# A change to a kernel

A Trainium2 kernel in raw Bass. Each change is traced through the code before it is run; then its result is given, and at the end why.

## The inputs

From the reference program:

~~~python
kernel_name = 'mk_flamingo_gated_d1_seqx_r4_5f5b74'
~~~

The reference program's inputs, by name, type and shape:

~~~text
x: float32 [4, 512, 512]
ctx_2048: float32 [4, 1024, 512]
g_xattn: float32 [1]
g_ffn: float32 [1]
L0_xattn_Wq: float32 [512, 512]
L0_xattn_bq: float32 [512]
L0_xattn_Wkv: float32 [512, 1024]
L0_xattn_bkv: float32 [1024]
L0_xattn_Wp: float32 [512, 512]
L0_xattn_bp: float32 [512]
L0_ffn_w1: float32 [2048, 512]
L0_ffn_b1: float32 [2048]
L0_ffn_ln_g: float32 [2048]
L0_ffn_ln_b: float32 [2048]
L0_ffn_w2: float32 [512, 2048]
L0_ffn_b2: float32 [512]
~~~

## The kernel

This version passes the check below. Parts that the changes do not touch are left out, as marked.

~~~python
from contextlib import ExitStack
import numpy as np
import concourse.bass as bass
from concourse import mybir
F32 = mybir.dt.float32
BF16 = mybir.dt.bfloat16
FP16 = mybir.dt.float16
ALU = mybir.AluOpType
ACT = mybir.ActivationFunctionType
AX_X = mybir.AxisListType.X
RADD = bass.bass_isa.ReduceOp.add
RMAX = bass.bass_isa.ReduceOp.max
P = 128
C = 512
CT = C // P
H = 16
D = C // H
ROWS = 4 * 512
KEYS = 4 * 1024
QT = ROWS // P
KT = KEYS // P
INNER = 2048
IT = INNER // P
EPS = 1e-5
QK_SCALE = float(np.float32(1.0) / np.float32(np.sqrt(D)))
ROUND = 1.5 * 2.0 ** 23
UP16 = 1024.0
UP16S = 1536.0
UNITS = H * QT
CHUNK = 1024
NCH = KEYS // CHUNK
STEPS = UNITS * NCH
BLK = CHUNK // P
def ds(start, size):
    return bass.ds(start, size)
def after(eng, sem, value):
    if not isinstance(value, int) or value > 0:
        eng.wait_ge(sem, value)
def pipelined(eng, total, unroll, lag, step):
    edge = -(-lag // unroll)
    for r in range(edge):
        for s in range(unroll):
            step(r * unroll + s, s)
    with eng.Fori(edge * unroll, total - unroll + 1, unroll) as g:
        for s in range(unroll):
            step(g + s, s)
    for r in range(edge):
        for s in range(unroll):
            step(total + r * unroll + s, s)
def live(g, total):
    return not isinstance(g, int) or 0 <= g < total
def unit_of(g):
    return g >> 2 if isinstance(g, int) else (g >> 2) & (UNITS - 1)
def heads(ap):
    return ap.rearrange("p (h d) -> p h d", d=D)
def per_head(ap):
    return ap.unsqueeze(2).to_broadcast([P, H, D])
class Core:
    def __init__(self, nc, stack, stage):
        self.nc, self.stack, self.stage = nc, stack, stage
    def sb(self, name, shape, dt):
        return self.stack.enter_context(self.nc.sbuf_tensor(f"{self.stage}_{name}", shape, dt))
    def ps(self, name, shape, dt):
        return self.stack.enter_context(self.nc.psum_tensor(f"{self.stage}_{name}", shape, dt))
    def sem(self, name):
        return self.stack.enter_context(self.nc.semaphore(f"{self.stage}_{name}"))
def keep_alloc(c):
    return {
        "ident32": c.sb("ident32", [P, P], F32),
        "identb": c.sb("identb", [P, P], BF16),
# ... lines 71 to 79 left out
def project_queries(nc, t, kept, next_loads):
    with ExitStack() as stack:
# ... lines 82 to 89 left out
        q_int = [c.sb(f"q_int{i}", [P, C], BF16) for i in range(2)]
        q_stage = c.sb("q_stage", [P, H // 4, ROWS], BF16)
        small = c.sb("small", [P, 3, H], F32)
        stats = c.sb("stats", [P, 6], F32)
        mv = c.sb("mv", [P, 2, 2], F32)
        sd = c.sb("sd", [P, 2], F32)
        rstd = c.sb("rstd", [P, 2], F32)
        eps = c.sb("eps", [P, 1], F32)
        w_in = [[c.sb(f"w{w}_in{i}", [P, C], F32) for i in range(2)] for w in (1, 2)]
        w_abs = [c.sb(f"w_abs{i}", [P, C], BF16) for i in range(2)]
        sums = c.sb("sums", [P, 2, QT], F32)
        total = c.sb("total", [P, 2], F32)
        total_all = c.sb("total_all", [P, 2], F32)
        ps_in = [c.ps(f"ps_in{i}", [P, CT, P], F32) for i in range(2)]
        ps_q = [c.ps(f"ps_q{i}", [P, C], F32) for i in range(2)]
        ps_t = [c.ps(f"ps_t{i}", [P, CT, P], BF16) for i in range(2)]
        q_weights_in = c.sem("q_weights_in")
        x_loaded = [c.sem(f"x_loaded{i}") for i in range(2)]
        w_loaded = [c.sem(f"w_loaded{i}") for i in range(2)]
        w_summed = c.sem("w_summed")
        q_stored = c.sem("q_stored")
        const = c.sem("const")
        ident_math = c.sem("ident_math")
        stats_ready = c.sem("stats_ready")
        rstd_ready = c.sem("rstd_ready")
        var_ready = c.sem("var_ready")
        sd_ready = c.sem("sd_ready")
        xn_ready = c.sem("xn_ready")
        x_turned = c.sem("x_turned")
        x_kept = c.sem("x_kept")
        q_ready = c.sem("q_ready")
        q_math = c.sem("q_math")
        qint_ready = c.sem("qint_ready")
        q_turned = c.sem("q_turned")
        q_kept = c.sem("q_kept")
        total_ready = c.sem("total_ready")
        total_all_ready = c.sem("total_all_ready")
        w_math = c.sem("w_math")
        x_tiles = t["x"].rearrange("b (i p) c -> p (b i) c", p=P)
        w_pieces = [t["L0_ffn_w1"].rearrange("(i p) c -> p i c", p=P),
                    t["L0_ffn_w2"].rearrange("o (j c) -> (o j) c", c=C).rearrange("(i p) c -> p i c", p=P)]
        QPER = 6
        with nc.Block() as block:
            @block.sync
            def _(sp):
                for i in range(2):
                    sp.dma_start(x_in[i][:, :], x_tiles[:, i, :]).then_inc(x_loaded[i], 16)
                sp.dma_start(wq[:, :, :], t["L0_xattn_Wq"].rearrange("(k p) n -> p k n", p=P)).then_inc(q_weights_in, 16)
                sp.dma_start(bq[:, :], t["L0_xattn_bq"].partition_broadcast(P)).then_inc(q_weights_in, 16)
                for i in range(2):
                    for w in range(2):
                        sp.dma_start(w_in[w][i][:, :], w_pieces[w][:, i, :]).then_inc(w_loaded[i], 16)
                with sp.Fori(2, QT - 1, 2) as g:
                    for s in range(2):
                        sp.wait_ge(xn_ready, g + (s - 1))
                        sp.dma_start(x_in[s][:, :], x_tiles[:, ds(g + s, 1), :]).then_inc(x_loaded[s], 16)
                        sp.wait_ge(w_summed, 2 * (g + (s - 1)))
                        for w in range(2):
                            sp.dma_start(w_in[w][s][:, :], w_pieces[w][:, ds(g + s, 1), :]).then_inc(w_loaded[s], 16)
                for buffer, source, sem in next_loads:
                    sp.dma_start(buffer, source).then_inc(sem, 16)
                sp.wait_ge(q_stored, 16 * 4 * (H // 4))
            @block.tensor
            def _(pe):
                pe.wait_ge(const, 1)
                pe.wait_ge(q_weights_in, 32)
                def step(g, s):
                    if live(g - 1, QT):
                        r = (s - 1) % 2
                        after(pe, xn_ready, g)
                        after(pe, x_kept, g - 2)
                        for k in range(CT):
                            last = pe.transpose(ps_in[r][:, k, :], norm[r][:, k * P:(k + 1) * P], kept["ident32"][:, :])
                        last.then_inc(x_turned, 1)
                    if live(g - 2, QT):
                        after(pe, x_kept, g - 1)
                        after(pe, q_math, QPER * (g - 4) + 1)
                        for k in range(CT):
                            last = pe.matmul(ps_q[s][:, :], inT[s][:, k, :], wq[:, k, :], start=(k == 0), stop=(k == CT - 1))
                        last.then_inc(q_ready, 1)
                    if live(g - 4, QT):
                        after(pe, qint_ready, g - 3)
                        after(pe, q_kept, g - 5)
                        for k in range(CT):
                            last = pe.transpose(ps_t[s][:, k, :], q_int[s][:, k * P:(k + 1) * P], kept["identb"][:, :])
                        last.then_inc(q_turned, 1)
                pipelined(pe, QT, 2, 6, step)
            @block.scalar
            def _(act):
                act.wait_ge(const, 2)
                def step(g, s):
                    if live(g, QT):
                        after(act, var_ready, g + 1)
                        after(act, xn_ready, g - 1)
                        act.activation(sd[:, s:s + 1], mv[:, s, 1:2], ACT.Sqrt, bias=eps[:, 0:1]).then_inc(sd_ready, 1)
                    if live(g, QT):
                        act.wait_ge(w_loaded[s], 16 * (g - s) + 32)
                        after(act, w_summed, 2 * g)
                    if live(g - 1, QT):
                        r = (s - 1) % 2
                        after(act, x_turned, g)
                        after(act, q_ready, g - 2)
                        act.copy(inT[r][:, :, :], ps_in[r][:, :, :]).then_inc(x_kept, 1)
                    if live(g, QT):
                        for w in range(2):
                            act.activation(w_abs[w][:, :], w_in[w][s][:, :], ACT.Abs,
                                           accum_out=sums[:, w, ds(g, 1)]).then_inc(w_summed, 1)
                    if live(g - 5, QT):
                        r = (s - 5) % 2
                        after(act, q_turned, g - 4)
                        act.copy(q_stage[:, :, ds((g - 5) * P, P)], ps_t[r][:, 0:CT, :]).then_inc(q_kept, 1)
                pipelined(act, QT, 2, 6, step)
            @block.gpsimd
            def _(pool):
                pool.memset(kept["ident32"][:, :], 0.0).then_inc(ident_math, 1)
                pool.wait_ge(ident_math, 1)
                pool.affine_select(out=kept["ident32"][:, :], in_=kept["ident32"][:, :], compare_op=ALU.not_equal,
                                   fill=1.0, base=0, pattern=[[-1, P]], channel_multiplier=1).then_inc(ident_math, 1)
                pool.wait_ge(ident_math, 2)
                pool.tensor_copy(kept["identb"][:, :], kept["ident32"][:, :])
                pool.tensor_copy(kept["ident16"][:, :], kept["ident32"][:, :]).then_inc(const, 1)
                for i in range(4):
                    pool.wait_ge(q_kept, (i + 1) * QT // 4)
                    part = slice(i * ROWS // 4, (i + 1) * ROWS // 4)
                    for g in range(H // 4):
                        pool.dma_start(t["q_ints"][4 * g:4 * g + 4, :, part].rearrange("h d r -> (h d) r"),
                                       q_stage[:, g, part]).then_inc(q_stored, 16)
                pool.wait_ge(total_ready, 1)
                pool.partition_all_reduce(total_all[:, :], total[:, :], P, RADD).then_inc(total_all_ready, 1)
            @block.vector
            def _(dve):
                dve.wait_ge(const, 1)
                dve.memset(eps[:, :], EPS).then_inc(const, 1)
                sq_tiles = kept["sq"][:, :].rearrange("p (h i) -> p h i", i=QT)
                def step(g, s):
                    if live(g, QT):
                        dve.wait_ge(x_loaded[s], 8 * (g - s) + 16)
                        after(dve, var_ready, g)
                        after(dve, xn_ready, g - 1)
                        dve.bn_stats(stats[:, :], x_in[s][:, :]).then_inc(stats_ready, 1)
                    if live(g - 1, QT):
                        after(dve, sd_ready, g)
# ... lines 232 to 234 left out
                    if live(g, QT):
                        if isinstance(g, int) and g == 0:
                            dve.wait_ge(stats_ready, 1)
                        dve.bn_aggr(mv[:, s, :], stats[:, :]).then_inc(var_ready, 1)
# ... lines 239 to 275 left out
def tiles_and_pieces(t):
    return (t["ctx_2048"].rearrange("b (i p) c -> p (b i) c", p=P),
            t["L0_ffn_w1"].rearrange("(i p) c -> p i c", p=P),
            t["L0_ffn_w2"].rearrange("(i p) (j c) -> p i j c", p=P, c=C))
def project_keys_values(nc, t, kept, wkv, bkv, weights_in, ctx_in, ctx_loaded, w_in, w_loaded):
    with ExitStack() as stack:
# ... lines 282 to 294 left out
        GRP = 8
# ... lines 296 to 326 left out
        UNROLL = 8
        NPER = 9
        with nc.Block() as block:
            @block.sync
            def _(sp):
                def step(g, s):
                    if live(g, KT) and live(g - 2, KT):
                        after(sp, ctx_turned, g - 1)
                        sp.dma_start(ctx_in[s % 2][:, :], ctx_tiles[:, ds(g, 1), :]).then_inc(ctx_loaded[s % 2], 16)
                        piece = w2_pieces[:, ds((g - s) >> 3, 1), s // 2, :] if s % 2 else w1_pieces[:, ds(g >> 1, 1), :]
                        after(sp, tern_ready, g - 1)
                        sp.dma_start(w_in[s % 2][:, :], piece).then_inc(w_loaded[s % 2], 16)
                    if s % 2 and live(g - 4, KT):
                        after(sp, parts_kept, 2 * (g - 3))
                        sp.dma_start(t["k_parts"][:, :, ds((g - 5) * P, 2 * P)].rearrange("h p r -> p h r"),
                                     k_stage[(s - 4) % 4 // 2][:, :, :]).then_inc(k_stored[(s - 4) % 4 // 2], 16)
                pipelined(sp, KT, UNROLL, 5, step)
                for i in range(KT // GRP):
                    sp.wait_ge(v_int_ready, (i + 1) * GRP)
                    sp.dma_start(t["v_ints"][:, :, i * GRP * D:(i + 1) * GRP * D].rearrange("h p k -> p h k"),
                                 v_int[i % 2][:, :, :, :].rearrange("p h k d -> p h (k d)")).then_inc(v_stored[i % 2], 16)
                for i in range(2):
                    sp.wait_ge(k_stored[i], 16 * KT // 4)
                    sp.wait_ge(v_stored[i], 16 * KT // GRP // 2)
            @block.tensor
            def _(pe):
                pe.wait_ge(weights_in, 32)
                def step(g, s):
                    if live(g, KT):
                        pe.wait_ge(ctx_loaded[s % 2], 8 * (g - s % 2) + 16)
                        after(pe, ctx_kept, g - 1)
                        for k in range(CT):
                            last = pe.transpose(ps_in[s % 2][:, k, :], ctx_in[s % 2][:, k * P:(k + 1) * P], kept["ident32"][:, :])
                        last.then_inc(ctx_turned, 1)
                    if live(g - 2, KT):
                        after(pe, tern_ready, g - 1)
                        after(pe, w_kept, g - 3)
                        for k in range(CT):
                            last = pe.transpose(ps_w[s % 2][:, k, :], tern[s % 2][:, k * P:(k + 1) * P], kept["identb"][:, :])
                        last.then_inc(w_turned, 1)
                    if live(g - 1, KT):
                        r = (s - 1) % 2
                        after(pe, ctx_kept, g)
                        after(pe, kv_math, NPER * (g - 2) + 1 if live(g - 2, KT) else 0)
                        for k in range(CT):
                            last = pe.matmul(ps_k[:, :], inT[r][:, k, :], wkv[:, k, 0:C], start=(k == 0), stop=(k == CT - 1))
                        last.then_inc(k_ready, 1)
                        after(pe, kv_math, NPER * (g - 2) + 4 if live(g - 2, KT) else 0)
                        for k in range(CT):
                            last = pe.matmul(ps_v[:, :], inT[r][:, k, :], wkv[:, k, C:2 * C], start=(k == 0), stop=(k == CT - 1))
                        last.then_inc(v_ready, 1)
                    if live(g - 3, KT):
                        r = (s - 3) % 2
                        after(pe, parts_ready, g - 2)
                        for half in range(2):
                            after(pe, parts_kept, 2 * (g - 4) + half + 1 if live(g - 4, KT) else 0)
                            for h in range(half * H // 2, (half + 1) * H // 2):
                                last = pe.transpose(ps_t[half][0:3 * D, h % (H // 2), :],
                                                    parts[r][:, h, :, :].rearrange("p a d -> p (a d)"), kept["identb"][:, :])
                            last.then_inc(parts_turned, 1)
                pipelined(pe, KT, UNROLL, 4, step)
            @block.scalar
            def _(act):
                def step(g, s):
                    if live(g, KT):
                        after(act, ctx_turned, g + 1)
                        after(act, v_ready, g - 1)
                        act.copy(inT[s % 2][:, :, :], ps_in[s % 2][:, :, :]).then_inc(ctx_kept, 1)
                    if live(g - 4, KT):
                        r = (s - 4) % 4
                        if r % 2 == 0 and live(g - 8, KT):
                            after(act, k_stored[r // 2], 4 * (g - r) - 16)
                        for half in range(2):
                            after(act, parts_turned, 2 * (g - 4) + half + 1)
                            act.copy(k_stage[r // 2][:, half * H // 2:(half + 1) * H // 2, (r % 2) * P:(r % 2 + 1) * P],
                                     ps_t[half][0:3 * D, :, :]).then_inc(parts_kept, 1)
                    if live(g - 2, KT):
                        r = (s - 2) % UNROLL
                        after(act, w_turned, g - 1)
                        if r % 2:
                            act.copy(kept["w2T"][:, r // 2 * CT:(r // 2 + 1) * CT, ds((g - 2 - r) * (P // UNROLL), P)],
                                     ps_w[s % 2][:, :, :]).then_inc(w_kept, 1)
                        else:
                            act.copy(kept["w1T"][:, :, ds((g - 2) * (P // 2), P)], ps_w[s % 2][:, :, :]).then_inc(w_kept, 1)
                    if live(g - 2, KT):
                        r = (s - 2) % 2
                        after(act, kv_math, NPER * (g - 1))
                        after(act, parts_turned, 2 * (g - 3) if live(g - 3, KT) else 0)
                        act.copy(parts[r][:, :, 0, :], heads(kq[r][:, :])).then_inc(hi_ready, 1)
                        after(act, rest_ready, g - 1)
                        act.copy(parts[r][:, :, 1, :], heads(rest[r][:, :])).then_inc(mid_ready, 1)
                pipelined(act, KT, UNROLL, 4, step)
            @block.gpsimd
            def _(pool):
                def step(g, s):
                    if live(g - 2, KT):
                        r = (s - 2) % 2
                        after(pool, hi_ready, g - 1)
                        after(pool, parts_ready, g - 3)
                        pool.tensor_tensor(heads(rest[r][:, :]), heads(kq[r][:, :]), parts[r][:, :, 0, :],
                                           ALU.subtract).then_inc(rest_ready, 1)
                        after(pool, mid_ready, g - 1)
                        pool.tensor_tensor(parts[r][:, :, 2, :], heads(rest[r][:, :]), parts[r][:, :, 1, :],
                                           ALU.subtract).then_inc(parts_ready, 1)
                pipelined(pool, KT, UNROLL, 4, step)
                pool.wait_ge(v_mag, 1)
                pool.partition_all_reduce(v_top[:, :], v_max[:, :], P, RMAX).then_inc(v_max_all, 1)
                pool.wait_ge(v_math, 3)
                for i in range(KT // GRP // 2, KT // GRP):
                    block_ = v_raw[:, i * GRP:(i + 1) * GRP, :]
                    pool.tensor_tensor(block_, block_, v_inv[:, :].unsqueeze(1).to_broadcast([P, GRP, C]), ALU.mult).then_inc(v_norm, 1)
# ... lines 438 to 498 left out
def attend(nc, t, kept, o_sum, den):
    with ExitStack() as stack:
# ... lines 501 to 534 left out
        PER_HEAD = QT * NCH
        X_LAG, T_LAG, E_LAG, V_LAG, O_LAG = 1, 7, 8, 9, 13
        UNROLL = 16
        BY_ACT = (1, 3, 5, 7, 9, 11, 14)
        def kept_inc(r):
            mine = [i for i in range(UNROLL) if (i in BY_ACT) == (r in BY_ACT)]
            return 1 if r != mine[-1] else UNROLL - len(mine) + 1
        def wait_kept(eng, g, r):
            done = sum(kept_inc(i) for i in range(r + 1) if (i in BY_ACT) == (r in BY_ACT))
            after(eng, kept_act if r in BY_ACT else kept_dve, g + (done - r))
        with nc.Block() as block:
            @block.sync
            def _(sp):
                def load(h, s):
                    after(sp, scores_ready, PER_HEAD * (h - 1) + 1 if not isinstance(h, int) or h else 0)
                    sp.dma_start(k_head[:, s * KEYS:(s + 1) * KEYS],
                                 t["k_parts"][ds(h, 1), :, :].rearrange("a p r -> p (a r)")).then_inc(head_loaded, 16)
                    for part in range(3):
                        sp.dma_start(q_head[part * D:(part + 1) * D, s * ROWS:(s + 1) * ROWS],
                                     t["q_ints"][ds(h, 1), :, :].rearrange("a p r -> p (a r)")).then_inc(head_loaded, 16)
                def load_values(h, u):
                    after(sp, pv_ready, NCH * (h * QT - 1 + u))
                    sp.dma_start(v_unit[u][:, :], t["v_ints"][ds(h, 1), :, :].rearrange("a p k -> p (a k)")).then_inc(v_loaded[u], 16)
                load(0, 0)
                load_values(0, 0)
                sp.dma_start(v_unit[1][:, :], t["v_ints"][0, :, :]).then_inc(v_loaded[1], 16)
                load(1, 1)
                with sp.Fori(1, H - 2, 2) as h:
                    for s in range(2):
                        load(h + (s + 1), s)
                        for u in range(2):
                            load_values(h + s, u)
                for u in range(2):
                    load_values(H - 1, u)
            @block.tensor
            def _(pe):
                at_unit, at_head = [0], [0]
                def step(g, s):
                    if live(g, STEPS):
                        if s == 0:
                            pe.wait_ge(head_loaded, ((g >> 6) + 1) * 64)
                            at_head[0] = pe.snap(((g >> 6) & 1) * KEYS) if not isinstance(g, int) else ((g >> 6) & 1) * KEYS
                        if s % NCH == 0:
                            at_unit[0] = pe.snap(((g >> 2) & 31) * P) if not isinstance(g, int) else ((g >> 2) & 31) * P
                        after(pe, scaled_ready, g - 1)
                        for j in range(CHUNK // 512):
                            last = pe.matmul(scores[s % 2][:, j * 512:(j + 1) * 512], q_head[:, ds(at_unit[0], P)],
                                             k_head[:, ds(at_head[0] + ((s % NCH) * CHUNK + j * 512), 512)],
                                             start=True, stop=True)
                        last.then_inc(scores_ready, 1)
                    if live(g - V_LAG, STEPS):
                        wait_kept(pe, g - V_LAG, (s - V_LAG) % UNROLL)
                    if live(g - T_LAG, STEPS):
                        r = (s - T_LAG) % 8
                        after(pe, upped_ready, g - T_LAG + 1)
                        for j in range(BLK):
                            at = (r % NCH) * CHUNK + j * P
                            last = pe.transpose(turned[r % 2][:, j, :], upped[r // NCH][:, at:at + P], kept["ident16"][:, :])
                        last.then_inc(turned_ready, 1)
                    if live(g - V_LAG, STEPS):
                        r = (s - V_LAG) % 8
                        if r % NCH == 0:
                            after(pe, o_kept, g - V_LAG - NCH)
                            pe.wait_ge(v_loaded[r // NCH], (((g - V_LAG) >> 6) + 1) * 16)
                        for j in range(BLK):
                            at = ((r % NCH) * BLK + j) * D
                            last = pe.matmul(ps_o[r // NCH][:, 0:D], probsT[r % 4][:, j, :], v_unit[r // NCH][:, at:at + D],
                                             start=(r % NCH == 0 and j == 0), stop=(r % NCH == NCH - 1 and j == BLK - 1))
                        last.then_inc(pv_ready, 1)
                pipelined(pe, STEPS, UNROLL, O_LAG, step)
            @block.vector
            def _(dve):
                dve.memset(c255[:, :], 255.0).then_inc(const, 1)
                at_unit = [0]
                def step(g, s):
                    r = (s - E_LAG) % UNROLL
                    if r not in BY_ACT and live(g - E_LAG, STEPS):
                        after(dve, turned_ready, g - E_LAG + 1)
                        dve.tensor_scalar(probsT[r % 4][:, :, :], turned[r % 2][:, :, :], -UP16, None,
                                          ALU.add).then_inc(kept_dve, kept_inc(r))
                    if s % NCH == 0 and live(g - 1, STEPS):
                        u = (s - 1) % 8 // NCH
                        after(dve, scaled_ready, g)
                        dve.tensor_reduce(bias_row[:, u:u + 1], bias[:, u * NCH:(u + 1) * NCH], AX_X,
                                          ALU.min).then_inc(row_ready, 1)
                    if live(g, STEPS):
                        if s % NCH == 0:
                            at_unit[0] = g >> 2 if isinstance(g, int) else dve.snap(unit_of(g))
                        dve.wait_ge(scores_ready, g + 1)
                        after(dve, exp_ready, g - 3)
                        dve.tensor_scalar(scaled[s % 4][:, :], scores[s % 2][:, :], kept["nsq"][:, ds(at_unit[0], 1)], None,
                                          ALU.mult, ALU.min, accum_out=bias[:, s % 8:s % 8 + 1]).then_inc(scaled_ready, 1)
                    if s % NCH == O_LAG % NCH and live(g - O_LAG, STEPS):
                        dve.wait_ge(pv_ready, g - O_LAG + NCH)
                        unit = unit_of(g - O_LAG)
                        dve.tensor_copy(o_sum[:, ds((unit & (QT - 1)) * C + (unit >> 4 & (H - 1)) * D, D)],
                                        ps_o[(s - O_LAG) % 8 // NCH][:, 0:D]).then_inc(o_kept, NCH)
                pipelined(dve, STEPS, UNROLL, O_LAG, step)
                dve.wait_ge(den_ready, UNITS)
                dve.tensor_reduce(den[:, :], den_parts[:, :].rearrange("p (u c) -> p u c", c=NCH), AX_X, ALU.add)
            @block.scalar
            def _(act):
                def step(g, s):
                    r = (s - E_LAG) % UNROLL
                    if r in BY_ACT and live(g - E_LAG, STEPS):
                        after(act, turned_ready, g - E_LAG + 1)
                        act.activation(probsT[r % 4][:, :, :], turned[r % 2][:, :, :], ACT.Copy,
                                       bias=-UP16).then_inc(kept_act, kept_inc(r))
                    if live(g - X_LAG, STEPS):
                        r = (s - X_LAG) % 8
                        u = r // NCH
                        after(act, scaled_ready, g - X_LAG + 1)
                        after(act, upped_ready, g - X_LAG - 7)
                        act.activation(expo[u][:, (r % NCH) * CHUNK:(r % NCH + 1) * CHUNK], scaled[r % 4][:, :], ACT.Exp,
                                       bias=bias[:, r:r + 1], scale=-1.0, accum_out=sums[:, r:r + 1]).then_inc(exp_ready, 1)
                        if r % NCH == NCH - 1:
                            act.wait_ge(row_ready, ((g - X_LAG) >> 2) + 1)
                            act.activation(fac[:, u * NCH:(u + 1) * NCH], bias[:, u * NCH:(u + 1) * NCH], ACT.Exp,
                                           bias=bias_row[:, u:u + 1], scale=-1.0).then_inc(fac_ready, 1)
                pipelined(act, STEPS, UNROLL, O_LAG, step)
            @block.gpsimd
            def _(pool):
                pool.wait_ge(const, 1)
                def step(unit, u):
                    if not live(unit, UNITS):
                        return
                    part = slice(u * NCH, (u + 1) * NCH)
                    pool.wait_ge(fac_ready, unit + 1)
                    after(pool, upped_ready, NCH * (unit - 1))
                    pool.tensor_tensor(fac255[:, part], fac[:, part], c255[:, :], ALU.mult).then_inc(fac255_ready, 1)
                    pool.wait_ge(fac255_ready, unit + 1)
                    after(pool, turned_ready, NCH * (unit - 1))
                    pool.tensor_tensor(den_parts[:, ds(unit * NCH, NCH)], sums[:, part], fac[:, part], ALU.mult).then_inc(den_ready, 1)
                    for j in range(NCH):
                        pool.tensor_scalar(upped[u][:, j * CHUNK:(j + 1) * CHUNK], expo[u][:, j * CHUNK:(j + 1) * CHUNK],
                                           fac255[:, u * NCH + j:u * NCH + j + 1], UP16, ALU.mult, ALU.add).then_inc(upped_ready, 1)
                pipelined(pool, UNITS, 2, 2, step)
def mix(nc, t, kept, o_sum, den, ints_T, step_1, next_loads):
    with ExitStack() as stack:
        c = Core(nc, stack, "mix")
        GRP = 4
# ... lines 676 to 723 left out
        RPER = 9
        N_LAG = GRP + 2
        x_tiles = t["x"].rearrange("b (i p) c -> p (b i) c", p=P)
        with nc.Block() as block:
            @block.sync
            def _(sp):
                sp.dma_start(wp[:, :, :], t["L0_xattn_Wp"].rearrange("(k p) n -> p k n", p=P)).then_inc(loaded, 16)
                sp.dma_start(bp[:, :], t["L0_xattn_bp"].partition_broadcast(P)).then_inc(loaded, 16)
                sp.dma_start(gate[:, :], t["g_xattn"].partition_broadcast(P)).then_inc(loaded, 16)
                for i in range(GRP):
                    sp.dma_start(x_in[i][:, :], x_tiles[:, i, :]).then_inc(x_loaded[i], 16)
                for buffer, source, sem in next_loads:
                    sp.dma_start(buffer, source).then_inc(sem, 16)
                with sp.Fori(GRP, QT - GRP + 1, GRP) as g:
                    for s in range(GRP):
                        sp.wait_ge(x_ready, g + (s - GRP + 1))
                        sp.dma_start(x_in[s][:, :], x_tiles[:, ds(g + s, 1), :]).then_inc(x_loaded[s], 16)
                for i in range(GRP):
                    sp.wait_ge(x_loaded[i], 16 * QT // GRP)
            @block.gpsimd
            def _(pool):
                pool.wait_ge(p_step_ready, 2)
                steps = p_step[:, 1, :].rearrange("p (h i) -> p h i", i=QT)
                def step(g, s):
                    if live(g, QT):
                        after(pool, out_ready, g - 1)
                        pool.tensor_tensor(heads(scaled[s % 2][:, :]), heads(o_sum[:, ds(g * C, C)]),
                                           steps[:, :, ds(g, 1)].to_broadcast([P, H, D]), ALU.mult).then_inc(scaled_ready, 1)
                        pool.wait_ge(scaled_ready, g + 1)
                        after(pool, out_turned, g - 1)
                        pool.tensor_tensor(out[s % 2][:, :], scaled[s % 2][:, :], kept["sv"][:, :], ALU.mult).then_inc(out_ready, 1)
                pipelined(pool, QT, GRP, GRP, step)
            @block.tensor
            def _(pe):
                pe.wait_ge(loaded, 48)
                def step(g, s):
                    if live(g, QT):
                        after(pe, out_kept, g - 1)
                        pe.wait_ge(out_ready, g + 1)
                        for k in range(CT):
                            last = pe.transpose(ps_in[s % 2][:, k, :], out[s % 2][:, k * P:(k + 1) * P], kept["ident32"][:, :])
                        last.then_inc(out_turned, 1)
                    if live(g - 1, QT):
                        r = (s - 1) % 2
                        after(pe, biased_ready, g - 2)
                        after(pe, out_kept, g)
                        for k in range(CT):
                            last = pe.matmul(ps_p[r][:, :], outT[r][:, k, :], wp[:, k, :], start=(k == 0), stop=(k == CT - 1))
                        last.then_inc(proj_ready, 1)
                    if live(g - N_LAG, QT):
                        after(pe, ints_kept, g - N_LAG - 1)
                        after(pe, upped_ready, g - N_LAG + 1)
                        for k in range(CT):
                            last = pe.transpose(ps_n[s % 2][:, k, :], upped[(s - N_LAG) % GRP][:, k * P:(k + 1) * P], kept["ident16"][:, :])
                        last.then_inc(ints_turned, 1)
                pipelined(pe, QT, GRP, N_LAG, step)
            @block.scalar
            def _(act):
                act.wait_ge(loaded, 48)
                act.activation(gate_tanh[:, :], gate[:, :], ACT.Tanh).then_inc(gate_ready, 1)
                act.wait_ge(const, 1)
                def step(g, s):
                    if live(g, QT):
                        after(act, proj_ready, g - 1)
                        after(act, out_turned, g + 1)
                        act.copy(outT[s % 2][:, :, :], ps_in[s % 2][:, :, :]).then_inc(out_kept, 1)
                    if live(g - N_LAG, QT):
                        after(act, ints_turned, g - N_LAG + 1)
                        act.activation(ints_T[:, :, ds((g - N_LAG) * P, P)], ps_n[s % 2][:, :, :], ACT.Copy,
                                       bias=-UP16S).then_inc(ints_kept, 1)
                    if live(g - 1, QT):
                        i = (s - 1) % GRP
                        act.wait_ge(centred_ready, g)
                        after(act, dev_ready, g - 2)
                        act.activation(squares[i % 2][:, :], centred[i][:, :], ACT.Square, accum_out=dev[:, i:i + 1]).then_inc(dev_ready, 1)
                    if s == 0 and live(g - 1, QT):
                        act.wait_ge(dev_ready, g)
                        act.activation(sd[:, 0, :], dev[:, :], ACT.Sqrt, bias=eps[:, 0:1], scale=1.0 / C).then_inc(sd_ready, 1)
                        act.wait_ge(ms_ready, g >> 2)
                        act.activation(sd[:, 1, :], rms_in[:, :], ACT.Sqrt, bias=eps[:, 0:1]).then_inc(rms_ready, 1)
                pipelined(act, QT, GRP, N_LAG, step)
            @block.vector
            def _(dve):
# ... lines 807 to 811 left out
                def step(g, s):
                    if live(g, QT):
# ... lines 814 to 828 left out
                        dve.tensor_reduce(row[:, 0, s:s + 1], centred[s][:, :], AX_X, ALU.max,
                                          apply_absolute_value=True).then_inc(max_ready, 1)
                    if s == GRP - 1 and live(g, QT):
                        group = g >> 2
                        done = group * RPER
# ... lines 834 to 861 left out
def feed_forward(nc, t, kept, x1, ints_T, step_1, rows, loaded):
    with ExitStack() as stack:
        c = Core(nc, stack, "ffn")
        GRP = 4
        NG = QT // GRP
        NB = INNER // C
        b1, ln_g, ln_b, b2, gate = rows
        gate_tanh = c.sb("gate_tanh", [P, 1], F32)
        eps = c.sb("eps", [P, 1], F32)
        pre = [c.sb(f"pre{i}", [P, INNER], F32) for i in range(GRP)]
        act_out = [c.sb(f"act_out{i}", [P, INNER], F32) for i in range(GRP)]
        squares = c.sb("squares", [P, INNER], BF16)
        upped = [c.sb(f"upped{i}", [P, INNER], FP16) for i in range(2)]
# ... lines 875 to 889 left out
        ps_t = [c.ps(f"ps_t{i}", [P, IT // 2, P], FP16) for i in range(2)]
        ps_o = [c.ps(f"ps_o{i}", [P, C], F32) for i in range(2)]
        const = c.sem("const")
        gate_ready = c.sem("gate_ready")
        h_ready = c.sem("h_ready")
        pre_ready = c.sem("pre_ready")
        silu_ready = c.sem("silu_ready")
        gelu_ready = c.sem("gelu_ready")
        mean_ready = c.sem("mean_ready")
        dev_ready = c.sem("dev_ready")
        sd_ready = c.sem("sd_ready")
        rstd_ready = c.sem("rstd_ready")
        shift_ready = c.sem("shift_ready")
        norm_ready = c.sem("norm_ready")
        gain_ready = c.sem("gain_ready")
        y_ready = c.sem("y_ready")
        y_sq_ready = c.sem("y_sq_ready")
        y_max_ready = c.sem("y_max_ready")
        rms_ready = c.sem("rms_ready")
        row_math = c.sem("row_math")
        upped_ready = c.sem("upped_ready")
        ints_turned = c.sem("ints_turned")
        ints_kept = c.sem("ints_kept")
        out_ready = c.sem("out_ready")
        biased_ready = c.sem("biased_ready")
        result_ready = c.sem("result_ready")
        stored = [c.sem(f"stored{i}") for i in range(2)]
        RPER = 7
        out_tiles = t["out"].rearrange("b (i p) c -> p (b i) c", p=P)
        with nc.Block() as block:
            @block.sync
            def _(sp):
                with sp.Fori(0, QT - 1, 2) as g:
                    for s in range(2):
                        sp.wait_ge(result_ready, g + (s + 1))
                        sp.dma_start(out_tiles[:, ds(g + s, 1), :], x1[:, ds((g + s) * C, C)]).then_inc(stored[s], 16)
                for s in range(2):
                    sp.wait_ge(stored[s], 16 * QT // 2)
            @block.tensor
            def _(pe):
                def round_(G, _):
                    def first_product(i):
                        if live(G, NG):
                            tile = G * GRP + i
                            ints = pe.snap(tile * P) if not isinstance(tile, int) else tile * P
                            for j in range(NB):
                                after(pe, pre_ready, (tile - 1) * NB + (j + 1))
                                for k in range(CT):
                                    last = pe.matmul(ps_h[j][:, :], ints_T[:, k, ds(ints, P)], kept["w1T"][:, k, j * C:(j + 1) * C],
                                                     start=(k == 0), stop=(k == CT - 1))
                                last.then_inc(h_ready, 1)
                    def turn(i):
                        if live(G - 2, NG):
                            tile = (G - 2) * GRP + i
                            pe.wait_ge(upped_ready, tile + 1)
                            for half in range(2):
                                after(pe, ints_kept, 2 * tile - 1 + half)
                                for k in range(IT // 2):
                                    at = (half * (IT // 2) + k) * P
                                    last = pe.transpose(ps_t[half][:, k, :], upped[i % 2][:, at:at + P], kept["ident16"][:, :])
                                last.then_inc(ints_turned, 1)
                    def second_product(i):
                        if live(G - 2, NG):
                            tile = (G - 2) * GRP + i
                            pe.wait_ge(ints_kept, 2 * (tile + 1))
                            after(pe, biased_ready, tile - 1)
                            for k in range(IT):
                                last = pe.matmul(ps_o[i % 2][:, :], intsT2[i][:, k, :], kept["w2T"][:, k, :],
                                                 start=(k == 0), stop=(k == IT - 1))
                            last.then_inc(out_ready, 1)
                    first_product(0)
                    turn(0)
                    turn(1)
                    first_product(1)
                    turn(2)
                    turn(3)
                    first_product(2)
                    first_product(3)
                    for i in range(GRP):
                        second_product(i)
                pipelined(pe, NG, 1, 3, round_)
            @block.scalar
            def _(act):
                act.wait_ge(loaded, 80)
                act.activation(gate_tanh[:, :], gate[:, :], ACT.Tanh).then_inc(gate_ready, 1)
                act.wait_ge(const, 2)
                def round_(G, _):
                    if live(G - 1, NG):
                        act.wait_ge(dev_ready, G * GRP)
                        act.activation(sd[:, :], dev[:, :], ACT.Sqrt, bias=eps[:, 0:1], scale=1.0 / INNER).then_inc(sd_ready, 1)
                    if live(G - 2, NG):
                        act.wait_ge(y_sq_ready, (G - 1) * GRP)
                        act.activation(rms[:, :], y_sq[:, :], ACT.Sqrt, bias=eps[:, 0:1], scale=1.0 / INNER).then_inc(rms_ready, 1)
                    if live(G - 1, NG):
                        for i in range(GRP):
                            act.wait_ge(shift_ready, G)
                            after(act, upped_ready, (G - 2) * GRP + (i + 1))
                            act.activation(act_out[i][:, :], pre[i][:, :], ACT.Identity, bias=shift[:, i:i + 1],
                                           scale=rstd[:, i:i + 1]).then_inc(norm_ready, 1)
                    if live(G, NG):
                        first = G * GRP
                        for i in range(GRP):
                            act.wait_ge(pre_ready, (first + i + 1) * NB)
                            act.activation(pre[i][:, :], pre[i][:, :], ACT.Silu).then_inc(silu_ready, 1)
                        for i in range(GRP):
                            act.wait_ge(silu_ready, first + i + 1)
                            act.activation(pre[i][:, :], pre[i][:, :], ACT.Gelu, accum_out=h_sum[:, i:i + 1]).then_inc(gelu_ready, 1)
                        for i in range(GRP):
                            after(act, dev_ready, first + i)
                            act.wait_ge(mean_ready, first + i + 1)
                            act.activation(squares[:, :], pre[i][:, :], ACT.Square, bias=mean_neg[:, i:i + 1],
                                           accum_out=dev[:, i:i + 1]).then_inc(dev_ready, 1)
                        act.wait_ge(dev_ready, first + GRP)
                    if live(G - 1, NG):
                        first = (G - 1) * GRP
                        for i in range(GRP):
                            after(act, y_sq_ready, first + i)
                            act.wait_ge(y_ready, first + i + 1)
                            act.activation(squares[:, :], act_out[i][:, :], ACT.Square, accum_out=y_sq[:, i:i + 1]).then_inc(y_sq_ready, 1)
                pipelined(act, NG, 1, 3, round_)
            @block.gpsimd
            def _(pool):
                pool.memset(inv_n[:, :], -1.0 / INNER).then_inc(const, 1)
                pool.wait_ge(const, 2)
                pool.wait_ge(loaded, 80)
                def round_(G, _):
                    if live(G - 1, NG):
                        pool.wait_ge(mean_ready, G * GRP)
                        pool.wait_ge(rstd_ready, G)
                        pool.tensor_tensor(shift[:, :], mean_neg[:, :], rstd[:, :], ALU.mult).then_inc(shift_ready, 1)
                        for i in range(GRP):
                            pool.wait_ge(norm_ready, (G - 1) * GRP + (i + 1))
                            pool.tensor_tensor(act_out[i][:, :], act_out[i][:, :], ln_g[:, :], ALU.mult).then_inc(gain_ready, 1)
                    if live(G, NG):
                        for i in range(GRP):
                            pool.wait_ge(gelu_ready, G * GRP + (i + 1))
                            pool.tensor_tensor(mean_neg[:, i:i + 1], h_sum[:, i:i + 1], inv_n[:, i:i + 1], ALU.mult).then_inc(mean_ready, 1)
                pipelined(pool, NG, 1, 3, round_)
            @block.vector
            def _(dve):
                dve.memset(eps[:, :], EPS).then_inc(const, 1)
                dve.wait_ge(loaded, 80)
                dve.wait_ge(gate_ready, 1)
                def round_(G, _):
                    if live(G - 1, NG):
                        dve.wait_ge(sd_ready, G)
                        dve.reciprocal(rstd[:, :], sd[:, :]).then_inc(rstd_ready, 1)
                    if live(G - 2, NG):
                        first = (G - 2) * GRP
                        done = (G - 2) * RPER
# ... lines 1040 to 1052 left out
                    def quantise(i):
                        if live(G - 2, NG):
                            tile = (G - 2) * GRP + i
                            after(dve, ints_turned, 2 * (tile - 1))
                            dve.tensor_scalar(upped[i % 2][:, :], act_out[i][:, :], row[:, 4, i:i + 1], UP16S,
                                              ALU.mult, ALU.add).then_inc(upped_ready, 1)
                    def keep(i):
                        if live(G - 2, NG):
                            tile = (G - 2) * GRP + i
                            after(dve, out_ready, tile - GRP + 1)
                            for half in range(2):
                                dve.wait_ge(ints_turned, 2 * tile + 1 + half)
                                dve.tensor_scalar(intsT2[i][:, half * (IT // 2):(half + 1) * (IT // 2), :], ps_t[half][:, :, :],
                                                  -UP16S, None, ALU.add).then_inc(ints_kept, 1)
                    def first_product(i):
                        if live(G, NG):
                            tile = G * GRP + i
                            at = dve.snap(tile) if not isinstance(tile, int) else tile
                            after(dve, norm_ready, tile - GRP + 1)
                            for j in range(NB):
                                dve.wait_ge(h_ready, tile * NB + (j + 1))
                                dve.scalar_tensor_tensor(pre[i][:, j * C:(j + 1) * C], ps_h[j][:, :], step_1[:, ds(at, 1)],
                                                         b1[:, j * C:(j + 1) * C], ALU.mult, ALU.add).then_inc(pre_ready, 1)
                    def offset(i):
                        if live(G - 1, NG):
                            tile = (G - 1) * GRP + i
                            dve.wait_ge(gain_ready, tile + 1)
                            dve.tensor_tensor(act_out[i][:, :], act_out[i][:, :], ln_b[:, :], ALU.add).then_inc(y_ready, 1)
                            dve.wait_ge(y_ready, tile + 1)
                            dve.tensor_reduce(y_max[:, i:i + 1], act_out[i][:, :], AX_X, ALU.max,
                                              apply_absolute_value=True).then_inc(y_max_ready, 1)
                    def second_product(i):
                        if live(G - 2, NG):
                            tile = (G - 2) * GRP + i
                            after(dve, result_ready, tile)
                            dve.wait_ge(out_ready, tile + 1)
                            dve.scalar_tensor_tensor(biased[:, :], ps_o[i % 2][:, :], step_2[:, i:i + 1], b2[:, :],
                                                     ALU.mult, ALU.add).then_inc(biased_ready, 1)
                            dve.wait_ge(biased_ready, tile + 1)
                            dve.scalar_tensor_tensor(x1[:, ds(tile * C, C)], biased[:, :], gate_tanh[:, 0:1], x1[:, ds(tile * C, C)],
                                                     ALU.mult, ALU.add).then_inc(result_ready, 1)
                    quantise(0)
# ... lines 1095 to 1105 left out
                    for i in range(GRP):
                        offset(i)
                        second_product(i)
                pipelined(dve, NG, 1, 3, round_)
def gated_layer(nc, x, ctx_2048, g_xattn, g_ffn, L0_xattn_Wq, L0_xattn_bq, L0_xattn_Wkv, L0_xattn_bkv, L0_xattn_Wp, L0_xattn_bp,
                L0_ffn_w1, L0_ffn_b1, L0_ffn_ln_g, L0_ffn_ln_b, L0_ffn_w2, L0_ffn_b2, out):
    t = {
# ... lines 1113 to 1117 left out
        "k_parts": nc.dram_tensor("k_parts", (H, 3 * D, KEYS), BF16, kind="Internal").ap(),
        "q_ints": nc.dram_tensor("q_ints", (H, D, ROWS), BF16, kind="Internal").ap(),
        "v_ints": nc.dram_tensor("v_ints", (H, P, KT * D), BF16, kind="Internal").ap(),
    }
    with ExitStack() as stack:
        c = Core(nc, stack, "layer")
        kept = keep_alloc(c)
        with ExitStack() as kv_stack:
# ... lines 1126 to 1139 left out
            project_keys_values(nc, t, kept, wkv, bkv, kv_loaded, ctx_in, ctx_loaded, w_in, w_loaded)
        o_sum = c.sb("o_sum", [P, ROWS // P * C], F32)
        den = c.sb("den", [P, UNITS], F32)
        attend(nc, t, kept, o_sum, den)
        ints_T = c.sb("ints_T", [P, CT, ROWS], BF16)
        step_1 = c.sb("step_1", [P, QT], F32)
        sources = (L0_ffn_b1, L0_ffn_ln_g, L0_ffn_ln_b, L0_ffn_b2, g_ffn)
        rows = [c.sb(name, [P, source.shape[0]], F32) for name, source in zip(("b1", "ln_g", "ln_b", "b2", "gate"), sources)]
        rows_loaded = c.sem("rows_loaded")
        mix(nc, t, kept, o_sum, den, ints_T, step_1,
            [(row[:, :], source.partition_broadcast(P), rows_loaded) for row, source in zip(rows, sources)])
        feed_forward(nc, t, kept, o_sum, ints_T, step_1, rows, rows_loaded)
_INS = ["x", "ctx_2048", "g_xattn", "g_ffn", "L0_xattn_Wq", "L0_xattn_bq", "L0_xattn_Wkv", "L0_xattn_bkv", "L0_xattn_Wp", "L0_xattn_bp",
        "L0_ffn_w1", "L0_ffn_b1", "L0_ffn_ln_g", "L0_ffn_ln_b", "L0_ffn_w2", "L0_ffn_b2"]
_OUTS = [((4, 512, C), "float32")]
def kernel(**inputs):
# ... lines 1156 to 1161 left out
    for name in _INS:
        a = _np.ascontiguousarray(inputs[name])
        arrays[f"in_{name}_dram"] = a
        args.append(nc.dram_tensor(f"in_{name}_dram", a.shape, _mybir.dt.from_np(a.dtype), kind="ExternalInput").ap())
    for i, (shape, dtype) in enumerate(_OUTS):
        dt = _mybir.dt.from_np(_np.dtype(dtype))
        args.append(nc.dram_tensor(f"out_{i}_dram", shape, dt, kind="ExternalOutput").ap())
    gated_layer(nc, *args)
    r = _run(nc, [arrays], core_ids=[0])
    return r.results[0]["out_0_dram"]
~~~

## The check

Each version is built for the chip and then run in the instruction-level simulator with its race detector on. The run must end, and the outputs must be finite and agree with the reference within bounds. A version can fail by a data race, a semaphore race, a deadlock, NaN or inf, wrong values, a read of memory that it has not written, or a refusal by the build. The simulator fills memory that was never written with NaN and refuses most reads of bytes that still belong to an earlier tile.

## Change 1, to the kernel above

~~~diff
--- before.py
+++ after.py
@@ -129,6 +129,12 @@
         w_pieces = [t["L0_ffn_w1"].rearrange("(i p) c -> p i c", p=P),
                     t["L0_ffn_w2"].rearrange("o (j c) -> (o j) c", c=C).rearrange("(i p) c -> p i c", p=P)]
         QPER = 6
+        def store_queries(eng, i):
+            eng.wait_ge(q_kept, (i + 1) * QT // 4)
+            part = slice(i * ROWS // 4, (i + 1) * ROWS // 4)
+            for g in range(H // 4):
+                eng.dma_start(t["q_ints"][4 * g:4 * g + 4, :, part].rearrange("h d r -> (h d) r"),
+                              q_stage[:, g, part]).then_inc(q_stored, 16)
         with nc.Block() as block:
             @block.sync
             def _(sp):
@@ -148,6 +154,7 @@
                             sp.dma_start(w_in[w][s][:, :], w_pieces[w][:, ds(g + s, 1), :]).then_inc(w_loaded[s], 16)
                 for buffer, source, sem in next_loads:
                     sp.dma_start(buffer, source).then_inc(sem, 16)
+                store_queries(sp, 3)
                 sp.wait_ge(q_stored, 16 * 4 * (H // 4))
             @block.tensor
             def _(pe):
@@ -208,12 +215,8 @@
                 pool.wait_ge(ident_math, 2)
                 pool.tensor_copy(kept["identb"][:, :], kept["ident32"][:, :])
                 pool.tensor_copy(kept["ident16"][:, :], kept["ident32"][:, :]).then_inc(const, 1)
-                for i in range(4):
-                    pool.wait_ge(q_kept, (i + 1) * QT // 4)
-                    part = slice(i * ROWS // 4, (i + 1) * ROWS // 4)
-                    for g in range(H // 4):
-                        pool.dma_start(t["q_ints"][4 * g:4 * g + 4, :, part].rearrange("h d r -> (h d) r"),
-                                       q_stage[:, g, part]).then_inc(q_stored, 16)
+                for i in range(3):
+                    store_queries(pool, i)
                 pool.wait_ge(total_ready, 1)
                 pool.partition_all_reduce(total_all[:, :], total[:, :], P, RADD).then_inc(total_all_ready, 1)
             @block.vector
@@ -902,6 +905,7 @@
         shift_ready = c.sem("shift_ready")
         norm_ready = c.sem("norm_ready")
         gain_ready = c.sem("gain_ready")
+        gain_last = c.sem("gain_last")
         y_ready = c.sem("y_ready")
         y_sq_ready = c.sem("y_sq_ready")
         y_max_ready = c.sem("y_max_ready")
@@ -916,6 +920,8 @@
         stored = [c.sem(f"stored{i}") for i in range(2)]
         RPER = 7
         out_tiles = t["out"].rearrange("b (i p) c -> p (b i) c", p=P)
+        def by_vector(G, i):
+            return isinstance(G, int) and G == NG and i % 2 == 1
         with nc.Block() as block:
             @block.sync
             def _(sp):
@@ -1018,6 +1024,8 @@
                         pool.wait_ge(rstd_ready, G)
                         pool.tensor_tensor(shift[:, :], mean_neg[:, :], rstd[:, :], ALU.mult).then_inc(shift_ready, 1)
                         for i in range(GRP):
+                            if by_vector(G, i):
+                                continue
                             pool.wait_ge(norm_ready, (G - 1) * GRP + (i + 1))
                             pool.tensor_tensor(act_out[i][:, :], act_out[i][:, :], ln_g[:, :], ALU.mult).then_inc(gain_ready, 1)
                     if live(G, NG):
@@ -1076,7 +1084,12 @@
                     def offset(i):
                         if live(G - 1, NG):
                             tile = (G - 1) * GRP + i
-                            dve.wait_ge(gain_ready, tile + 1)
+                            if by_vector(G, i):
+                                dve.wait_ge(norm_ready, tile + 1)
+                                dve.tensor_tensor(act_out[i][:, :], act_out[i][:, :], ln_g[:, :], ALU.mult).then_inc(gain_last, 1)
+                                dve.wait_ge(gain_last, (i + 1) // 2)
+                            else:
+                                dve.wait_ge(gain_ready, tile + 1 - sum(by_vector(G, j) for j in range(i)))
                             dve.tensor_tensor(act_out[i][:, :], act_out[i][:, :], ln_b[:, :], ALU.add).then_inc(y_ready, 1)
                             dve.wait_ge(y_ready, tile + 1)
                             dve.tensor_reduce(y_max[:, i:i + 1], act_out[i][:, :], AX_X, ALU.max,
~~~

### Trace

1. Hunks in the diff's order.
 - `store_queries(eng, i)` is new in `project_queries`. It touches `q_kept`, `q_stage`, `t["q_ints"]` and `q_stored`.
 - SP calls `store_queries(sp, 3)` after `next_loads` and before its `q_stored` wait.
 - The pool loop over four parts becomes three parts, `store_queries(pool, i)`.
 - `gain_last` is a new semaphore in `feed_forward`.
 - `by_vector(G, i)` is a new predicate.
 - Pool skips its `ln_g` multiply on `act_out[i]` where the predicate holds, and with it one wait on `norm_ready` and one increment of `gain_ready`.
 - `offset(i)` on the vector engine takes those multiplies over, and its `gain_ready` count is adjusted.

2. `store_queries`, indices. With QT = 16 and ROWS = 2048, part i waits `q_kept` for 4, 8, 12, 16 and takes columns 0:512, 512:1024, 1024:1536, 1536:2048. ACT writes `q_stage[:, :, ds((g - 5) * P, P)]` and increments `q_kept` by 1 per tile. Tile 3 ends at column 512, tile 15 at 2048. For i = 3 the wait of 16 covers tiles 12 to 15, so SP reads only bytes already written. The call's names (`q_kept`, `q_stage`, `t`) all exist before the `def`.

3. Is the SP transfer legal? `q_stage` and `q_ints` are both BF16, so there is no cast. The Trainium skill's DMA page ties cast and accumulate to the GpSimd queue, and this is a plain copy. The source `q_stage[:, g, part]` is 128 partitions by 512 contiguous elements. The destination `(h d) r` is 4 × 32 = 128 rows of 512. Descriptor counts are nowhere near 65,535 per engine, so the operand is fine on HWDGE.

4. Do transfers from two queues collide in DRAM? Pool writes columns 0:1536 of every head and SP writes 1536:2048, so the bytes are disjoint. Both read `q_stage` only, and no ACT write follows a tile's part. No pair conflicts.

5. Semaphore count on `q_stored`. Pool issues 3 × 4 = 12 transfers, SP issues 4, each worth 16: 12 × 16 + 4 × 16 = 256. The only printed wait is `sp.wait_ge(q_stored, 16 * 4 * (H // 4))` = 256. A smaller value could be met by mixed partial increments, but 256 is the whole sum, so every engine's increment must have arrived.
 The skill's DMA rules table also says to dedicate a semaphore, to have it 0 at first DMA use, and to wait for multiples of 16. `q_stored` serves only these stores. It is shared by a software and a hardware queue, and SP's first use can come when it already holds up to 192. The semaphore itself starts at 0 for the first DMA on it. This stays a small doubt, because the printed lines show no check against two queues.

6. Can SP stall others by waiting for `q_kept` 16? All x and weight loads and `next_loads` are issued before it. ACT reaches `q_kept` 16 from `q_turned`, PE from `qint_ready`, and neither has a printed wait on anything SP does later. The pool wait removed with part 3 was `q_kept` ≥ 16. After it pool only waits `total_ready` and reads `total`, which that wait did not guard. There is no cycle, and `total_all` depends on its own semaphore.

7. When does `by_vector` hold? NG = 4. `pipelined(..., NG, 1, 3, round_)` has edge 3: G = 0, 1, 2 as ints, `Fori(3, 4, 1)` with one trip standing for 3, then G = 4, 5, 6 as ints. `G == NG` is met only at G = 4, where `live(G - 1, NG)` is live(3) and true. Pool and vector use the same total and lag, so both take the same branch. At the `Fori` trip G stands for 3 and not for NG = 4, so the old path is kept.

8. Counts on `gain_ready`. Pool at G = 1, 2, 3 gives 12. At G = 4, i = 0 gives 13 and i = 2 gives 14. Vector at G = 1, i = 3: tile 3, waits 4 − 0 = 4. At the `Fori` trip the sum is 0 and the wait is tile + 1. At G = 4, i = 0 waits 13 − 0 = 13 and i = 2 has tile 14, waits 15 − 1 = 14. Both are reachable and name exactly the multiply that precedes them. At G = 5 and 6 `live(G - 1, NG)` is false.

9. The taken-over multiplies. i = 1: tile 13, waits `norm_ready` 14, multiplies, `gain_last` becomes 1, waits (1 + 1) // 2 = 1. i = 3: tile 15, waits `norm_ready` 16, `gain_last` becomes 2, waits (3 + 1) // 2 = 2. The Vector page warns that the DRAIN does not make a same-engine read after write safe. Here `dve.wait_ge(gain_last, ...)` stands between the multiply and the in-place add, and `y_ready` between the add and the reduce. The accesses are ordered by completion.

10. Who wrote the bytes the multiply reads? `act_out[1]` comes from the ACT Identity with `norm_ready` on it; ACT increments in tile order, 4 per G, so 14 means tiles up to 13 are done. `ln_g` is in `rows`, and vector has `dve.wait_ge(loaded, 80)`, the five row loads of 16. Both are complete.

11. Could an older reader of `act_out[1]` still be live when vector writes it? Group 2's value is read by quantise of tile 9 and by ACT's Square. The ACT Identity of tile 13 waits `upped_ready` (4 − 2) × 4 + 2 = 10, covering tile 9. ACT also passed `y_sq_ready` 12 before it. Group 2's pool multiply of that buffer preceded `y_ready`. The multiply sits behind `norm_ready` 14, hence behind all of them. Pool at G = 4 touches only `act_out[0]` and `act_out[2]`. No overlap remains.

12. Later readers: ACT's Square waits `y_ready` first + i + 1 with first = 12, and vector increments `y_ready` in tile order as before. At G = 5 quantise runs on vector after `y_ready` waits inside `offset`. Pool's skipped `norm_ready` waits guarded only the skipped instructions; after i = 2 it has no work for G = 5 or 6.

13. Is there a cycle at G = 4? Vector waits `norm_ready` 14. ACT needs `shift_ready` 4, from pool after `rstd_ready` 4, and vector issues that reciprocal at the head of the round. ACT also needs `upped_ready` up to 12 from quantise of tiles 8 to 11. The call to `quantise(0)` precedes the offset loop. The lines that call the others are left out, but pool's old `norm_ready` wait and hence the old `gain_ready` wait needed the same ACT steps, so the new wait asks for no more than the old chain did.

14. Operands: `act_out[i]` and `ln_g` are [128, 2048] F32 in SBUF, both starting in quadrant 0, so the two-input quadrant rule is not touched. No buffer is added. One semaphore is added. The product is a plain F32 multiply on either engine. Left-out parts of `round_` could hold another `gain_ready` use, and are not guessed at.

15. Forecast: no certain or possible fault was found. The riskiest new access is the in-place multiply of `act_out[1]` and `act_out[3]` on the vector engine, closed by `dve.wait_ge(norm_ready, tile + 1)` before and `dve.wait_ge(gain_last, (i + 1) // 2)` after. The remaining doubt is `q_stored` fed from two queues, closed by a wait for the complete sum of 256. A pass is expected.

Verdict before the run: it passes the check (chance of passing: 85 in 100).

### Result

The version failed with a semaphore race.

~~~text
SemaphoreRace: SP (I-100) increments semaphore 111:q_q_stored from 192 to 208 and is not ordered after Pool (I-756)'s wait for it >= 192, which can be met by Pool (I-440) (incremented it to 16), Pool (I-441) (incremented it to 32), Pool (I-442) (incremented it to 48), Pool (I-443) (incremented it to 64), Pool (I-445) (incremented it to 80), Pool (I-446) (incremented it to 96), Pool (I-447) (incremented it to 112), Pool (I-448) (incremented it to 128), Pool (I-450) (incremented it to 144), Pool (I-451) (incremented it to 160), Pool (I-452) (incremented it to 176), Pool (I-453) (incremented it to 192) and also by Pool (I-441) (incremented it to 32), Pool (I-442) (incremented it to 48), Pool (I-443) (incremented it to 64), Pool (I-445) (incremented it to 80), Pool (I-446) (incremented it to 96), Pool (I-447) (incremented it to 112), Pool (I-448) (incremented it to 128), Pool (I-450) (increm
~~~

## Trying a fix

The message concerns `q_stored`. Pool's twelve stores, the `store_queries(pool, i)` calls for i = 0, 1, 2, bring it to 3 × 4 × 16 = 192. Pool I-756 waits for that 192. No printed Pool line holds such a wait, so it is likely one placed at the block's end for Pool's own DMAs. SP I-100 is a store of `store_queries(sp, 3)`, taking the count from 192 to 208. Nothing orders it after Pool's wait, nor after Pool's twelve increments, so it could stand in for an unfinished one. The message is cut at `(increm`. The call with `sp` on the shared semaphore set this off. SP's wait for 256 does not protect Pool's smaller one. A repair must keep SP's increments off Pool's semaphore; a second semaphore does so and keeps the split.

~~~diff
--- before.py
+++ after.py
@@ -109,4 +109,5 @@
         w_summed = c.sem("w_summed")
         q_stored = c.sem("q_stored")
+        q_stored_last = c.sem("q_stored_last")
         const = c.sem("const")
         ident_math = c.sem("ident_math")
@@ -130,10 +131,10 @@
                     t["L0_ffn_w2"].rearrange("o (j c) -> (o j) c", c=C).rearrange("(i p) c -> p i c", p=P)]
         QPER = 6
-        def store_queries(eng, i):
+        def store_queries(eng, i, stored):
             eng.wait_ge(q_kept, (i + 1) * QT // 4)
             part = slice(i * ROWS // 4, (i + 1) * ROWS // 4)
             for g in range(H // 4):
                 eng.dma_start(t["q_ints"][4 * g:4 * g + 4, :, part].rearrange("h d r -> (h d) r"),
-                              q_stage[:, g, part]).then_inc(q_stored, 16)
+                              q_stage[:, g, part]).then_inc(stored, 16)
         with nc.Block() as block:
             @block.sync
@@ -155,6 +156,7 @@
                 for buffer, source, sem in next_loads:
                     sp.dma_start(buffer, source).then_inc(sem, 16)
-                store_queries(sp, 3)
-                sp.wait_ge(q_stored, 16 * 4 * (H // 4))
+                store_queries(sp, 3, q_stored_last)
+                sp.wait_ge(q_stored, 16 * 3 * (H // 4))
+                sp.wait_ge(q_stored_last, 16 * (H // 4))
             @block.tensor
             def _(pe):
@@ -217,5 +219,5 @@
                 pool.tensor_copy(kept["ident16"][:, :], kept["ident32"][:, :]).then_inc(const, 1)
                 for i in range(3):
-                    store_queries(pool, i)
+                    store_queries(pool, i, q_stored)
                 pool.wait_ge(total_ready, 1)
                 pool.partition_all_reduce(total_all[:, :], total[:, :], P, RADD).then_inc(total_all_ready, 1)
~~~

Pool alone now raises `q_stored`, to exactly 192, and SP alone raises `q_stored_last`, to 64. SP waits for both full sums, so all sixteen stores still end before the block does, and no increment lies beyond either wait. One more semaphore is used. The remaining risks are a left-out wait on `q_stored` for 256, which would now deadlock, and a fault in the `gain_last` part that the first message hid; the counts there hold, so both weigh little. Chance of passing: 90 in 100.

The patched version passed the check.

The run confirms that separate counts remove the race and let the version pass; it was not run on a chip. The patch cures the fault and keeps the split, at the price of one semaphore. The run does not show where Pool's wait comes from: the try's "likely" is a guess.

## Why change 1 failed

For a `>=` wait, an increment that the wait did not count makes no semaphore race with it if ordered after the wait, or after the increments it counted. Before the change, Pool issued all 16 stores, so no other queue's increment could fill in.

On a chip, the Trainium skill's DMA page says that transfers sharing a semaphore can satisfy a threshold before one has landed. Harm from Pool's early pass depends on what follows it; not run.

The trace in hindsight. Step 5 went wrong. It raised the right doubt, that `q_stored` "is shared by a software and a hardware queue", and kept it small because "the printed lines show no check against two queues". It had cleared the count by "256 is the whole sum", but the full sum protects only SP's wait. Step 5 weighed "the only printed wait" and did not allow for one on Pool's side; step 15 then called the doubt closed by the wait for 256, and found no possible fault.

Pool's partial total, 12 × 16, was within reach in step 5 and was not tested as a threshold that SP's increments could help to meet.

Step 4's disjoint columns are right, but they answer a data race and not a semaphore race. The recounts in steps 7, 8 and 9 agree with the code, and the `gain_last` change stands unchanged in the patched version.

To carry over. When a change splits the DMAs of one semaphore over two issuing queues, test each queue's own partial sum as a threshold and look for an order between the groups. A wait for the full sum is safe itself, but it does not clear a smaller wait on the same semaphore elsewhere.
